# A change to a kernel

A Trainium2 kernel in Tile. Each change is traced through the code before it is run; then its result is given, and at the end why.

## The inputs

From the reference program:

~~~python
kernel_name = 'mk_adj_preln_d2_adj_512_f6270d'
def setup_inputs(seed: int = 0):
    np.random.seed(seed)
    _w = jnp.asarray
    def _rec_inputs():
        import jax
        import jax.numpy as jnp
        _gk = jax.random.key(seed)
        x = -0.0002928 + 1 * jax.random.normal(jax.random.fold_in(_gk, 1), (4096, 512), jnp.float32)
        _a = jax.random.bernoulli(jax.random.fold_in(_gk, 2), 0.00390625, (4096, 4096))
        _a = jnp.logical_or(_a, jnp.swapaxes(_a, -1, -2))
        _a = jnp.logical_or(_a, jnp.eye(4096, dtype=bool))
        _af = _a.astype(jnp.float32)
        _af = _af * jax.random.uniform(jax.random.fold_in(_gk, 3), (4096, 4096), jnp.float32, 0.05, 1)
        adj = _af
        return x, adj
    x, adj = _rec_inputs()
    def _L0_gnn_setup():
        import jax, jax.numpy as jnp
        import numpy as np
        N = 8192
        DIN = 512
        DOUT = 512
        key = jax.random.key(seed)
        k1, k2, k3 = jax.random.split(key, 3)
        x = jax.random.normal(k1, (N, DIN), dtype=jnp.float32)
        adj = jax.random.uniform(k2, (N, N), dtype=jnp.float32)
        W = jax.random.normal(k3, (DIN, DOUT), dtype=jnp.float32) * (1.0 / np.sqrt(DIN))
        b = jnp.zeros((DOUT,), dtype=jnp.float32)
        return {'x': x, 'adj': adj, 'W': W, 'b': b}
    _L0_gnn_all = _L0_gnn_setup()
    _L0_gnn_in = {k: v for k, v in _L0_gnn_all.items() if k in ('W', 'b', )}
    del _L0_gnn_all
    def _L1_gnn_setup():
        import jax, jax.numpy as jnp
        import numpy as np
        ALPHA = 0.2
        NEG_INF = -1000000000000.0
        key = jax.random.key(seed)
        k1, k2, k3, k4, k5 = jax.random.split(key, 5)
        N, F = (4096, 512)
        inp = jax.random.normal(k1, (N, F), dtype=jnp.float32)
        adj = jax.random.randint(k2, (N, N), 0, 2).astype(jnp.float32)
        W = jax.random.normal(k3, (F, F), dtype=jnp.float32) * (1.414 / np.sqrt(F))
        a = jax.random.normal(k4, (2 * F, 1), dtype=jnp.float32) * 0.05
        wtrans = jax.random.normal(k5, (2 * F, F), dtype=jnp.float32) * (1.414 / np.sqrt(1.5 * F))
        return {'inp': inp, 'adj': adj, 'W': W, 'a': a, 'wtrans': wtrans}
    _L1_gnn_all = _L1_gnn_setup()
    _L1_gnn_in = {k: v for k, v in _L1_gnn_all.items() if k in ('W', 'a', 'wtrans', )}
    del _L1_gnn_all
    return {
        "x": x,
        "adj": adj,
        "L0_gnn_W": _L0_gnn_in["W"],
        "L0_gnn_b": _L0_gnn_in["b"],
        "L1_gnn_W": _L1_gnn_in["W"],
        "L1_gnn_a": _L1_gnn_in["a"],
        "L1_gnn_wtrans": _L1_gnn_in["wtrans"],
    }
~~~

## The kernel

This version passes the check below. Parts that the changes do not touch are left out, as marked.

~~~python
from contextlib import ExitStack
from functools import partial
import concourse.bass as bass
import concourse.tile as tile
from concourse import bass_isa, mybir
from concourse._compat import with_exitstack
F32 = mybir.dt.float32
U8 = mybir.dt.uint8
U16 = mybir.dt.uint16
I32 = mybir.dt.int32
BF16 = mybir.dt.bfloat16
AF = mybir.ActivationFunctionType
ALU = mybir.AluOpType
AX = mybir.AxisListType
PSUM = bass.MemoryType.PSUM
DRAM = bass.MemoryType.DRAM
P = 128
IB = 512
GROUPS = ((26, 6), (16, 4), (20, 4), (0, 4), (4, 4), (8, 4), (12, 4), (24, 2))
EARLY = {(24, 2): (2,), (12, 4): (3,), (8, 4): (4,)}
PAIR0 = 16
Y_PARTS = (8, 11, 13)
T_PARTS = (7, 9)
EPS = 1e-5
ALPHA = 0.2
NEG = -1e12
RB = 64
NE = 8
CAPS = (168, 144, 168)
SHARES = (0.24, 0.163, 0.24)
NTAB = 8
CHUNKS = (8, 6, 8)
ROW_T = 512
ROW_W = 516
ROW = 644
MAXS = 40.0
TINY = 2.0**-110
def dense_layer1(
    tc, adj_t, wtrans, out, x1_dram, table, s_all, t_all, ident, ones, load_adj_t, bank
):
    nc = tc.nc
    N, F = out.shape
    NJ, NB, NT, FC = N // P, N // IB, IB // P, F // P
    NP = NJ // 2
    QJ, QR = NJ // NE, N // NE + 1
    nm = {}
    run_max = {}
    with tc.tile_pool(name="inp", bufs=1) as inp_pool, tc.tile_pool(
        name="nm_even", bufs=1
    ) as nm_even, tc.tile_pool(name="nm_odd", bufs=1) as nm_odd, tc.tile_pool(
        name="ain1", bufs=2
    ) as ain, tc.tile_pool(name="mrow", bufs=1) as mrow, tc.tile_pool(
        name="q", bufs=2
    ) as qpool, tc.tile_pool(name="wt", bufs=1) as wt_pool, tc.tile_pool(
        name="rows", bufs=1
    ) as rows, tc.tile_pool(name="tmp", bufs=1) as tmp, tc.tile_pool(
        name="p", bufs=3
    ) as p_pool, tc.tile_pool(name="u", bufs=1) as u_pool, tc.tile_pool(
        name="work1", bufs=1
    ) as work, tc.tile_pool(name="small1", bufs=2) as small:
        nt_all = small.tile([P, NJ], F32, tag="nt_all", name="nt_all", bufs=1)
        nc.vector.tensor_scalar(nt_all, t_all, -1.0, None, ALU.mult)
        t02_all = small.tile([P, NJ], F32, tag="t02_all", name="t02_all", bufs=1)
        nc.vector.tensor_scalar(t02_all, t_all, ALPHA, None, ALU.mult)
        inp = []
        for j in range(NJ):
            h = inp_pool.tile([P, F], F32, tag=f"inp{j}", name=f"inp{j}")
# ... lines 68 to 70 left out
        def make_mask(pool, b, jp, at):
            m = pool.tile([P, 2, IB], U8, tag=f"nm{jp}", name=f"nm{b}_{jp}")
            nc.vector.tensor_scalar(m, at, 0.0, None, ALU.is_le)
            nm[b, jp] = m
        def fold_max(b, j):
            m = nm[b, j // 2][:, j % 2, :]
            if j == 0:
                run_max[b] = [
                    mrow.tile([P, IB], F32, tag=f"run{g}", name=f"run{g}_{b}") for g in range(2)
                ]
            for g, bias in enumerate((t_all, nt_all)):
                r = run_max[b][g]
                q = r if j == 0 else qpool.tile([P, IB], F32, tag="q", name=f"q{b}_{j}_{g}")
                nc.scalar.activation(q, m, AF.Identity, bias=bias[:, j : j + 1], scale=NEG)
                if j:
                    nc.vector.tensor_tensor(r, r, q, ALU.max)
        wt_sb = wt_pool.tile([P, 2 * FC, F], F32, name="wt_sb")
        nc.scalar.dma_start(out=wt_sb, in_=wtrans.rearrange("(c p) f -> p c f", p=P))
        row = {}
        def max_unit(b, jp):
            at = load_adj_t(ain, b, jp)
            make_mask(nm_odd if b % 2 else nm_even, b, jp, at)
            for jj in range(2):
                fold_max(b, 2 * jp + jj)
        def make_rows(b):
            def tile_of(pool, tag):
                return pool.tile([P, IB], F32, tag=tag, name=f"{tag}_{b}")
            s_ps = bank(f"s_ps{b}")
            for it in range(NT):
                k = b * NT + it
                s_bc = small.tile([P, P], F32, tag="s_bc", name=f"s_bc{k}")
# ... lines 102 to 127 left out
        def weights_tile(b, g, j):
            a_row, b_row = row[b][g]
            p = p_pool.tile([P, IB], F32, tag="p", name=f"p{b}_{g}_{j}")
# ... lines 131 to 145 left out
        def inverse_sums(b, g, total):
# ... lines 147 to 155 left out
            rl = small.tile([P, NT], F32, tag=f"rl{g}", name=f"rl{b}_{g}")
# ... lines 157 to 160 left out
        def finish1(b, u, rl0, total1):
            rl = (rl0, inverse_sums(b, 1, total1))
            for it in range(NT):
                j = b * NT + it
                x1 = work.tile([P, F], F32, tag="x1", name=f"x1_{j}")
# ... lines 166 to 176 left out
                y = work.tile([P, F], F32, tag="y", name=f"y1_{j}", bufs=1)
# ... lines 178 to 181 left out
                e = work.tile([P, F], F32, tag="e", name=f"e{j}")
# ... lines 183 to 191 left out
        for b in range(NB):
            u, total, rl0 = {}, {}, None
            for g in range(2):
                acc = [bank(f"u{b}_{g}_{c}") for c in range(FC)]
                total[g] = small.tile([P, IB], F32, tag=f"tot{g}", name=f"tot{b}_{g}", bufs=1)
# ... lines 197 to 220 left out
                u[g] = u_pool.tile([P, FC, IB], F32, tag=f"u{g}", name=f"u_sb{b}_{g}")
# ... lines 222 to 241 left out
):
    nc = tc.nc
    N, F = x.shape
    NJ = N // P
    NP = NJ // 2
    FC = F // P
    RC = N // 4
    NR = N // RB
    NH = NR // 4
    EN = N // NE
    EJ = NJ // NE
    ER = EN + 1
    NC = sum(CHUNKS)
    FIRST = CHUNKS[0] * P
    MID = (CHUNKS[0] + CHUNKS[1]) * P
    LEN = NC * P
    STR = LEN + 2 * P
    RPT = NR // NTAB
    TT = RPT * RB // P
    late0, n_late = GROUPS[-1]
    tab0 = PAIR0 // TT
    LOFF = (0, CAPS[0], CAPS[0] + CAPS[1])
    sbuf = partial(tc.tile_pool, reuse_waits="tile")
    const = ctx.enter_context(sbuf(name="const", bufs=1))
    ps = ctx.enter_context(tc.tile_pool(name="ps", bufs=8, space=PSUM))
    dram = ctx.enter_context(tc.tile_pool(name="dram", bufs=1, space=DRAM))
    def bank(name):
        return ps.tile([P, 512], F32, tag="ps", name=name)
    ones = const.tile([P, P], F32, name="ones")
    nc.vector.memset(ones, 1.0)
    ident = const.tile([P, P], F32, name="ident")
    with sbuf(name="init", bufs=1) as init:
        column = init.tile([P, P], F32, name="column")
# ... lines 275 to 282 left out
    ident16 = const.tile([P, P], BF16, name="ident16")
    nc.gpsimd.tensor_copy(ident16, ident)
    d_all = const.tile([P, NJ], F32, name="d_all")
    s_all = const.tile([P, NJ], F32, name="s_all")
    t_all = const.tile([P, NJ], F32, name="t_all")
    base = const.tile([P, 1], F32, name="base")
    nc.vector.tensor_copy(base, line[:, 0:1])
    eighth = const.tile([P, 1], F32, name="eighth")
    nc.vector.memset(eighth, 0.0)
    for e in range(1, NE):
        step = const.tile([P, 1], F32, tag="step", name=f"step{e}")
# ... lines 294 to 296 left out
    sign = const.tile([P, 1], F32, name="sign")
    nc.gpsimd.memset(sign[:RB, :], 1.0)
    nc.gpsimd.memset(sign[RB:, :], -1.0)
    off = [const.tile([NH, NE, 3], I32, name=f"off{g}") for g in range(2)]
    idx = [const.tile([P, NH, NC], I32, name=f"idx{g}") for g in range(2)]
    count = const.tile([P, 2, 3], F32, name="count")
    listed = const.tile([P, 2, 3], F32, name="listed")
    room = [const.tile([NH, 1], F32, name=f"room{g}") for g in range(2)]
    x1_dram = [dram.tile([P, F], F32, tag=f"x1d{j}", name=f"x1d{j}") for j in range(NJ)]
    table = [
        dram.tile([NE * ER, ROW], I32, tag=f"table{g}", name=f"table{g}") for g in range(NTAB)
    ]
    s_dram = dram.tile([N], F32, tag="sd", name="sd")
    wa_dram = dram.tile([2, F], F32, tag="wad", name="wad")
    lst_dram = [dram.tile([NH * STR, 1], I32, tag=f"ld{g}", name=f"ld{g}") for g in range(2)]
    def rows_of(g, e):
        return table[g][e * ER : e * ER + EN, :].rearrange("(k p) c -> p k c", p=P)
    def load_adj_t(pool, b, jp):
        at = pool.tile([P, 2, IB], F32, tag="ain", name=f"at{b}_{jp}")
        nc.sync.dma_start(
            out=at,
            in_=adj_t[jp * 2 * P : (jp + 1) * 2 * P, b * IB : (b + 1) * IB].rearrange(
                "(c p) i -> p c i", p=P
            ),
        )
        return at
    steps = [(c, r) for c in range(3) for r in range(CAPS[c] // 8)]
    def place(c, n, side):
        p = SHARES[c]
        return (n + side * 8 * (n * (1 - p)) ** 0.5) / p
    def window(n):
        c, r = steps[n]
        lo = max(8 * r, int(place(c, 8 * r, -1)) // 8 * 8) if r else 0
        return min(lo, EN - 64), min(EN, int(place(c, 8 * r + 8, 1)) // 8 * 8 + 8)
    def list_round(keys, lst, n):
        c, r = steps[n]
        lo, hi = window(n)
        top = lst[:, LOFF[c] + 8 * r : LOFF[c] + 8 * r + 8]
        nc.vector.max(top, keys[:, c, lo:hi])
        if r + 1 < CAPS[c] // 8:
            nc.vector.match_replace(keys[:, c, lo:hi], top, keys[:, c, lo:hi], 0.0)
    def count_listed(g, c, lst):
        one = make_pool.tile([P, EN], F32, tag="flag16", name=f"listed{g}_{c}")[:, : CAPS[c]]
        nc.vector.tensor_scalar(
            one, lst[:, LOFF[c] : LOFF[c] + CAPS[c]], 0.0, None, ALU.is_gt
        )
        nc.vector.tensor_reduce(listed[:, g, c : c + 1], one, AX.X, ALU.add)
    def table_rows(g, c, lst):
        li = make_pool.tile([P, CAPS[c]], I32, tag=f"li{c}", name=f"li{g}_{c}")
        src = lst[:, LOFF[c] : LOFF[c] + CAPS[c]]
        nc.vector.tensor_scalar(li, src, -1.0, base, ALU.mult, ALU.add)
        return li
    def join(g, li, n):
        c, e = n // NE, n % NE
        return nc.gpsimd.indirect_dma_start(
            out=lst_dram[g][:, :],
            out_offset=bass.IndirectOffsetOnAxis(ap=off[g][:, e, c : c + 1], axis=0),
            in_=li[e * NH : (e + 1) * NH, :],
            in_offset=None,
        )
    def deal(g):
        src = lst_dram[g].rearrange("(b n) o -> b (n o)", n=STR)
        k = 0
        for n in CHUNKS:
            nc.gpsimd.dma_start(
                out=idx[g][:, :, k : k + n],
                in_=src[:, k * P : (k + n) * P].rearrange("b (p k) -> p b k", k=n),
            )
            k += n
    def mean_var(pool, xt, name, pin):
        st = pool.tile([P, 6], F32, tag="st", name=f"st{name}")
        i = nc.vector.bn_stats(st, xt)
        if pin:
            tc.keep_in_program_order(i)
        mv = pool.tile([P, 2], F32, tag="mv", name=f"mv{name}")
        nc.vector.bn_aggr(mv, st)
        return mv
    others = [g for g in range(NTAB) if g != tab0]
    def put_row(queue, g, j, h):
        return queue.dma_start(
            out=rows_of(g, j // EJ)[:, j % EJ, :ROW_W], in_=h.bitcast(I32)
        )
    def gather(gt, n, a):
        c = sum(CHUNKS[:a])
        for k in range(CHUNKS[a]):
            nc.gpsimd.indirect_dma_start(
                out=gt[:, k, :],
                out_offset=None,
                in_=table[2 * n // RPT],
                in_offset=bass.IndirectOffsetOnAxis(
                    ap=idx[n // NH][:, n % NH, c + k : c + k + 1], axis=0
                ),
            )
    def scores(s, z, t):
        n = z.shape[1]
        return nc.vector.tensor_tensor(
            z, t.to_broadcast([P, n, RB]), s.unsqueeze(1).to_broadcast([P, n, RB]), ALU.add
        )
    def exps(z, p, bound=False):
        nc.vector.scalar_tensor_tensor(z, z, ALPHA, z, ALU.mult, ALU.max)
        if bound:
            nc.vector.tensor_scalar(z, z, 2 * MAXS, -2 * MAXS, ALU.min, ALU.max)
        for g in range(2):
            nc.scalar.activation(p[:, :, g, :], z, AF.Exp, scale=(1.0, -1.0)[g])
    def mask_out(r, p, mask):
        m = mask[:, :, r % RPT * RB : (r % RPT + 1) * RB]
        for g in range(2):
            e = p[:, :, g, :]
            nc.vector.scalar_tensor_tensor(e, m, 0.0, e, ALU.is_gt, ALU.mult)
    def tree(pool, r, q, half, tag="tree", bufs=3):
        t = pool.tile([P, half, 2 * RB], F32, tag=tag, name=f"tree{r}", bufs=1)
        nc.vector.tensor_tensor(t, q[:, :half], q[:, half : 2 * half], ALU.add)
        while half > 2:
            n = half // 2
            nc.vector.tensor_tensor(t[:, :n], t[:, :n], t[:, half - n : half], ALU.add)
            half -= n
        total = pool.tile([P, 2 * RB], F32, tag="total", name=f"total{r}", bufs=bufs)
        nc.vector.tensor_tensor(total, t[:, 0], t[:, 1], ALU.add)
        return total
    def inverse_sums(pool, r, total):
        cs = bank(f"cs{r}")
        nc.tensor.matmul(cs[:, 0:1], total, ones[:, 0:1], start=True, stop=True)
        rl = pool.tile([P, 1], F32, tag="rl", name=f"rl{r}")
        nc.vector.reciprocal(rl, cs[:, 0:1])
        nc.vector.tensor_tensor(rl, rl, sign, ALU.mult)
        return rl
    def turn_u(r, u, ut):
        tp = ps.tile([P, FC, 2, RB], F32, tag="ps", name=f"tp{r}")
        for c in range(FC):
            nc.tensor.transpose(
                tp[:, c].rearrange("p g i -> p (g i)"), u[:, c * P : (c + 1) * P], ident
            )
        for g in range(2):
            nc.scalar.copy(ut[:, g, :, (r % 2) * RB : (r % 2 + 1) * RB], tp[:, :, g, :])
    late_mask = ctx.enter_context(sbuf(name="late_mask", bufs=1, side="right"))
    late_m = late_mask.tile([P, EJ, TT * P], U8, name="late_m")
    with sbuf(name="y0", bufs=1) as y_pool, sbuf(name="wa", bufs=1) as wa_pool, sbuf(name="bits", bufs=4) as bits_pool, sbuf(name="small0", bufs=4) as small, ExitStack() as rest, ExitStack() as lists:
        list_pool = lists.enter_context(sbuf(name="list", bufs=1, side="right"))
        rank = list_pool.tile([P, EN], F32, name="rank")
# ... lines 436 to 438 left out
        before = list_pool.tile([P, NE + 1, NH], F32, name="before")
# ... lines 440 to 444 left out
        start = list_pool.tile([NH, 1], F32, name="start")
# ... lines 446 to 448 left out
        flags = [list_pool.tile([P, EJ * NE, 2 * NH], BF16, name=f"flags{g}") for g in range(2)]
        keys, lst = {}, {}
        b_bc = wa_pool.tile([P, F], F32, name="b_bc")
        wa_bc = [wa_pool.tile([P, F], F32, tag=f"wa{g}", name=f"wa{g}") for g in range(2)]
        y_tiles = {}
        for k in (2, 1, 0):
            y_tiles[k] = y_pool.tile([P, Y_PARTS[k] * F], F32, tag=f"y{k}", name=f"y{k}")
        xs, hx_t, ars, parts, y0, xrs = {}, {}, {}, {}, {}, {}
        masks, marking = {}, []
        def make_keys(g):
            bits = make_pool.tile([P, 2, EJ * NE, NH], BF16, tag="flag16", name=f"flag16_{g}")
            kp = ps.tile([P, 2, EN], BF16, tag="ps", name=f"kp{g}")
            for a in range(2):
                nc.vector.tensor_scalar(bits[:, a], flags[g][:, :, a::2], 0.0, None, ALU.is_gt)
                for k in range(EJ):
                    nc.tensor.transpose(
                        kp[:, a, k * P : (k + 1) * P],
                        bits[:, a, k * NE : (k + 1) * NE].rearrange("p e b -> p (e b)"),
                        ident16,
                    )
            keys[g] = make_pool.tile([P, 3, EN], F32, tag="keys", name=f"keys{g}")
            lst[g] = make_pool.tile([P, sum(CAPS)], F32, tag="lst", name=f"lst{g}")
            key, cnt = keys[g], count[:, g]
            for a in range(2):
                nc.vector.tensor_tensor(key[:, 2 * a], kp[:, a], rank, ALU.mult)
            nc.vector.tensor_tensor(key[:, 1], key[:, 0], kp[:, 1], ALU.mult)
            for a in range(2):
                nc.vector.tensor_tensor(key[:, 2 * a], key[:, 2 * a], key[:, 1], ALU.subtract)
            one = make_pool.tile([P, EN], F32, tag="flag16", name=f"one{g}")
            for c in range(3):
                nc.vector.tensor_scalar(one, key[:, c], 0.0, None, ALU.is_gt)
                nc.vector.tensor_reduce(cnt[:, c : c + 1], one, AX.X, ALU.add)
        def make_places(g):
            cnt = count[:, g]
            o_ps = ps.tile([NH, NE + 1, 4], F32, tag="ps", name=f"o_ps{g}")
            for e in range(NE + 1):
                nc.tensor.matmul(o_ps[:, e, 0:3], before[:, e, :], cnt, start=True, stop=True)
            o = make_pool.tile([NH, NE, 3], F32, tag="o", name=f"o{g}")
            tot = make_pool.tile([NH, 4], F32, tag="tot", name=f"tot{g}")
            nc.vector.tensor_copy(tot[:, 0:3], o_ps[:, NE, 0:3])
            begin = make_pool.tile([NH, 3], F32, tag="begin", name=f"begin{g}")
# ... lines 490 to 504 left out
        def load_bias(ln_pool):
            b_row = ln_pool.tile([1, F], F32, tag="b_row", name="b_row", bufs=1)
            nc.scalar.dma_start(out=b_row, in_=b0)
            nc.gpsimd.partition_broadcast(b_bc, b_row)
        def load_weights(ln_pool):
            a_sb = small.tile([P, 2 * FC], F32, tag="a_sb", name="a_sb", bufs=1)
            tc.keep_in_program_order(nc.scalar.dma_start(out=a_sb, in_=a_cols))
            w1t = []
            for c in range(FC):
                w1t.append(ln_pool.tile([P, F], F32, tag="w1t", name=f"w1t{c}", bufs=FC))
                tc.keep_in_program_order(
                    nc.scalar.dma_start(out=w1t[c], in_=w1_t[c * P : (c + 1) * P, :])
                )
            return a_sb, w1t
        def weight_rows(ln_pool, a_sb, w1t):
            wp = bank("wa_ps")
            for c in range(FC):
                nc.tensor.matmul(
                    wp[0:2, :], a_sb[:, c::FC], w1t[c], start=c == 0, stop=c == FC - 1
                )
            row = ln_pool.tile([2, F], F32, tag="wa_row", name="wa_row", bufs=1)
            nc.scalar.copy(row, wp[0:2, :])
            nc.scalar.dma_start(out=wa_dram, in_=row)
            for g in range(2):
                nc.scalar.dma_start(out=wa_bc[g], in_=wa_dram[g].partition_broadcast(P))
        def normalize(out, xt, name, pin=False):
            mv = mean_var(small, xt, name, pin)
            r = small.tile([P, 2], F32, tag="rr", name=f"rr{name}")
            nc.vector.tensor_scalar(r[:, 0:1], mv[:, 1:2], EPS, None, ALU.add)
            nc.vector.reciprocal(r[:, 0:1], r[:, 0:1])
            nc.scalar.activation(r[:, 0:1], r[:, 0:1], AF.Sqrt)
            nc.vector.scalar_tensor_tensor(
                r[:, 1:2], mv[:, 0:1], -1.0, r[:, 0:1], ALU.mult, ALU.mult
            )
            nc.scalar.activation(out, xt, AF.Relu, bias=r[:, 1:2], scale=r[:, 0:1])
        def load_x(x_pool, queue, j):
            xs[j] = x_pool.tile([P, F], F32, tag="xt", name=f"xt{j}")
            queue.dma_start(out=xs[j], in_=x[j * P : (j + 1) * P, :])
        def turn_x(ln_pool, j, pin=False):
            hx = ln_pool.tile([P, F], F32, tag="hx", name=f"hx{j}", bufs=2)
            normalize(hx, xs.pop(j), f"a{j}", pin)
            tp = bank(f"tx{j}")
            for c in range(FC):
                i = nc.tensor.transpose(
                    tp[:, c * P : (c + 1) * P], hx[:, c * P : (c + 1) * P], ident
                )
                if pin:
                    tc.keep_in_program_order(i)
            hx_t[j] = ln_pool.tile([P, F], F32, tag="hx_t", name=f"hx_t{j}", bufs=4)
            nc.vector.tensor_copy(hx_t[j], tp)
        def load_adj(ain, j):
            ars[j] = []
            for c in range(4):
                ar = ain.tile([P, RC], F32, tag="ain", name=f"ar{j}_{c}")
                nc.sync.dma_start(
                    out=ar, in_=adj[j * P : (j + 1) * P, c * RC : (c + 1) * RC]
                )
                ars[j].append(ar)
        def sum_adj(j, pin):
            part = parts[j] = small.tile([P, 4], F32, tag="part", name=f"part{j}")
            for c, ar in enumerate(ars.pop(j)):
                if c != 1:
                    i = nc.scalar.activation(ar, ar, AF.Identity, accum_out=part[:, c : c + 1])
                else:
                    i = nc.vector.tensor_reduce(part[:, c : c + 1], ar, AX.X, ALU.add)
                if pin:
                    tc.keep_in_program_order(i)
        def project(w0_sb, j):
            yp = bank(f"yp{j}")
            for c in range(FC):
                nc.tensor.matmul(
                    yp,
                    hx_t[j][:, c * P : (c + 1) * P],
                    w0_sb[:, c, :],
                    start=c == 0,
                    stop=c == FC - 1,
                )
            return yp
        def scale(yp, j):
            rs = small.tile([P, 2], F32, tag="rs", name=f"rs{j}")
# ... lines 585 to 596 left out
        def pack(pool, i0, j0, at, pin=False):
# ... lines 598 to 602 left out
            elif k == 0:
                masks[i0] = pool.tile([P, EJ, w], U8, tag="m", name=f"m{i0}_{j0}")
# ... lines 605 to 613 left out
            if k + nj == EJ:
                for t in range(i0 // TT, (i0 + w // P - 1) // TT + 1):
                    a, b = max(i0, t * TT), min(i0 + w // P, (t + 1) * TT)
                    c = late0 % EJ + n_late if late else 0
                    nc.gpsimd.dma_start(
                        out=rows_of(t, e)[
                            :, c:, ROW_W + (a - t * TT) * P // 4 : ROW_W + (b - t * TT) * P // 4
                        ],
                        in_=masks[i0][:, c:, (a - i0) * P : (b - i0) * P].bitcast(I32),
                    )
                marking.append(partial(
                    nc.vector.tensor_reduce,
                    flags[half].rearrange("p (k e) b -> p k e b", e=NE)[:, :, e, r : r + w // RB],
                    m.bitcast(I32).rearrange("p c (b w) -> p c b w", w=RB // 4),
                    AX.X,
                    ALU.max,
                ))
        def mark():
            while marking:
                tc.keep_in_program_order(marking.pop(0)())
        def load_xr(j):
            xrs[j] = xin.tile([P, F], F32, tag="xr", name=f"xr{j}")
            nc.gpsimd.dma_start(out=xrs[j], in_=x[j * P : (j + 1) * P, :])
        def affine(y, acc, j):
            nc.vector.scalar_tensor_tensor(y, acc, d_all[:, j : j + 1], b_bc, ALU.mult, ALU.add)
            return y
        def new_y(work, j, k):
            if k < 0:
                return work.tile([P, F], F32, tag="y", name=f"y{j}", bufs=4)
            if k == 0:
                spare.append(make_pool.tile([P, 3, F], F32, tag="keys", name="spare"))
            return spare[0][:, k]
        def evict(i0, acc, work, _):
            return {
                i0 + k: affine(new_y(work, i0 + k, k - 3), a, i0 + k) for k, a in enumerate(acc)
            }
        def join_blocks(i0, n, acc, work, new_w):
            ys = {}
            for x in range(n // 2):
                p16, p23, p45, p7 = acc[x]
                j0, j1 = i0 + x, i0 + n // 2 + x
                ys[j0], ys[j1] = y, v = [new_y(work, j, -1) for j in (j0, j1)]
                w = new_w(f"w{j0}")[:, :H]
                nc.scalar.copy(y[:, :H], p16[:, :H])
                nc.vector.tensor_tensor(w, p16[:, H:], y[:, :H], ALU.add)
                nc.vector.tensor_tensor(y[:, H:], p45[:, H:], w, ALU.add)
                def first(p23=p23, y=y):
                    nc.vector.tensor_tensor(y, p23, y, ALU.add)
                def second(p7=p7, w=w, p45=p45, v=v):
                    two = "p (a f) -> p a f"
                    nc.vector.tensor_tensor(w, p7, w, ALU.add)
                    nc.vector.tensor_tensor(
                        v.rearrange(two, a=2),
                        p45.rearrange(two, a=2),
                        w.unsqueeze(1).to_broadcast([P, 2, H]),
                        ALU.add,
                    )
# ... lines 671 to 682 left out
        def finish0(work, j, y, h, prod):
            xt = xrs.pop(j)
            nc.vector.scalar_tensor_tensor(y, y, 0.0, xt, ALU.max, ALU.add)
            nc.gpsimd.dma_start(out=x1_dram[j], in_=y)
            nc.gpsimd.memset(h[:, ROW_T + 1 :], 0.0)
            normalize(h[:, :F], y, f"b{j}")
            def dot(g, vec):
                nc.vector.scalar_tensor_tensor(
                    prod(f"prod{j}_{g}"), h[:, :F], 1.0, wa_bc[g], ALU.mult, ALU.mult, accum_out=vec
                )
            dot(1, h[:, ROW_T : ROW_T + 1])
            put_row(nc.gpsimd, tab0, j, h)
            if late0 <= j < late0 + n_late:
                put_row(nc.sync, 0, j, h)
            elif GROUPS[-2][0] <= j < sum(GROUPS[-2]):
                puts.extend(partial(put_row, nc.sync, g, j, h) for g in others)
            else:
                for g in others:
                    put_row(nc.scalar, g, j, h)
            dot(0, s_all[:, j : j + 1])
            nc.vector.tensor_copy(t_all[:, j : j + 1], h[:, ROW_T : ROW_T + 1])
        def spread_s(i0, n):
            rows = bank(f"s_ps{i0}")
            nc.tensor.matmul(rows[:n, :P], s_all[:, i0 : i0 + n], ident, start=True, stop=True)
            row = small.tile([6, P], F32, tag="s_row", name=f"s_row{i0}", bufs=1)
            nc.scalar.copy(row[:n], rows[:n, :P])
            nc.scalar.dma_start(
                out=s_dram[i0 * P : (i0 + n) * P].rearrange("(k p) -> k p", p=P), in_=row[:n]
            )
        def load_at(pool, i0, n, j0, nj):
            at = pool.tile([P, nj, n * P], F32, tag="at", name=f"at{i0}_{j0}")
            nc.sync.dma_start(
                out=at,
                in_=adj_t[j0 * P : (j0 + nj) * P, i0 * P : (i0 + n) * P].rearrange(
                    "(c p) i -> p c i", p=P
                ),
            )
            return at
        def multiply(acc, j, at, between=None):
            for it, a in enumerate(acc):
                if between and it == len(acc) // 2:
                    between()
                nc.tensor.matmul(
                    a, at[:, 0, it * P : (it + 1) * P], y0[j], start=j == 0, stop=j == NJ - 1
                )
        H = F // 2
        ty = {}
        def sum_y(jp):
            k = 0 if jp < T_PARTS[0] else 1
            t = ty[jp] = t_tiles[k][:, jp - k * T_PARTS[0]]
            ya, yb = y0[2 * jp], y0[2 * jp + 1]
            sub = partial(nc.vector.tensor_tensor, op=ALU.subtract)
            sub(t[:, 1], yb[:, H:], ya[:, H:])
            sub(ya[:, H:], ya[:, H:], ya[:, :H])
            sub(t[:, 0], yb[:, H:], ya[:, H:])
            sub(t[:, 2], yb[:, :H], t[:, 0])
        def blocks_of(at, n):
            return at.rearrange("p (q c) (h w) -> p q c h w", c=2, h=2)
        def sum_at(pool, at, n, name):
            a = blocks_of(at, n)
            q, w = a.shape[1], a.shape[4]
            t = pool.tile([P, 4, q, w], F32, tag="sums", name=name)
            op = nc.vector.tensor_tensor
            op(t[:, 0], a[:, :, 0, 1], a[:, :, 1, 1], ALU.add)
            op(t[:, 1], t[:, 0], a[:, :, 0, 0], ALU.subtract)
            op(t[:, 2], a[:, :, 0, 0], a[:, :, 0, 1], ALU.subtract)
            op(t[:, 3], a[:, :, 1, 0], t[:, 1], ALU.subtract)
            return t
# ... lines 751 to 753 left out
            def product(x, out, left, right, first, final=False):
                i = nc.tensor.matmul(
                    out,
                    left[:, x * P : (x + 1) * P],
                    right,
                    start=jp == 0 and first,
                    stop=jp == NP - 1 and (final or not first),
                )
                if jp == 0:
                    tc.keep_in_program_order(i)
            def seventh(x):
                product(x, acc[x][3], t[:, 2, q], s[:, 1], x == 0, x + 1 == n // 2)
# ... lines 766 to 780 left out
        with sbuf(name="w0", bufs=1) as w0_pool, sbuf(name="ain", bufs=9) as ain, sbuf(name="xs", bufs=5) as x_pool, sbuf(name="at6", bufs=5) as at_pool, sbuf(name="bits6", bufs=3) as bits6, sbuf(name="ln", bufs=3) as ln_pool:
            dummy = ain.tile([P, RC], F32, tag="ain", name="dummy")
# ... lines 783 to 788 left out
            zero = ain.tile([P, RC], F32, tag="ain", name="zero")
# ... lines 790 to 799 left out
            w0_sb = w0_pool.tile([P, FC, F], F32, name="w0_sb")
# ... lines 801 to 807 left out
            warm = small.tile([P, 1], F32, tag="warm", name="warm0", bufs=1)
# ... lines 809 to 820 left out
            for j in range(NJ):
# ... lines 822 to 833 left out
                if j == NJ - 2:
                    weight_rows(ln_pool, *vectors)
                turn = partial(turn_x, ln_pool, j + 3, j < 2) if j < NJ - 3 else None
                multiply(acc, j, ats[j], turn)
                if j + 1 < NJ:
                    scale(yps.pop(j + 1), j + 1)
                pack(bits6, i0, j, ats.pop(j), j < 2)
                mark()
        pending = (GROUPS[0], partial(evict, i0, acc))
        listing, joining, spare = [], [], []
        puts = []
        def make_lists(g):
            make_keys(g)
            def rows_and_joins(c):
                count_listed(g, c, lst[g])
                li = table_rows(g, c, lst[g])
                joining.extend(partial(join, g, li, m) for m in range(c * NE, (c + 1) * NE))
                if c == 2:
                    joining.append(partial(deal, g))
            for n, (c, r) in enumerate(steps):
                listing.append(partial(list_round, keys[g], lst[g], n))
                if n == 5:
                    listing.append(partial(make_places, g))
                if r + 1 == CAPS[c] // 8:
                    listing.append(partial(rows_and_joins, c))
        def judge():
            ok = small.tile([P, 8], F32, tag="ok", name="ok", bufs=1)
# ... lines 861 to 868 left out
            for g, vec in enumerate((s_all, t_all)):
                sq = small.tile([P, NJ], F32, tag="sq", name=f"sq{g}", bufs=1)
# ... lines 871 to 875 left out
            all_ok = small.tile([P, 1], F32, tag="all_ok", name="all_ok", bufs=1)
# ... lines 877 to 881 left out
            verdict = const.tile([1, 1], I32, name="verdict")
            tc.keep_in_program_order(nc.vector.tensor_copy(verdict, ok_ps[0:1, 0:1]))
            return verdict
        def group(b, work, at_pool, sum_pool, step, prod, n_h=2):
# ... lines 886 to 891 left out
            def prepare(jp):
                if 2 * jp % nj == 0:
                    ats[jp] = load_at(at_pool, i0, n, 2 * jp, nj)
                    sums[jp] = sum_at(sum_pool, ats[jp], n, f"sums{i0}_{jp}")
                else:
                    ats[jp], sums[jp] = ats[jp - 1], sums[jp - 1]
                if b == 1:
                    sum_y(jp)
# ... lines 900 to 903 left out
            for jp in range(NP):
# ... lines 905 to 920 left out
                if jp < pn:
                    j = order[jp]
                    h = work.tile([P, ROW_W], F32, tag="h", name=f"h{j}", bufs=n_h)
# ... lines 924 to 935 left out
        for k in (1, 0):
            t_tiles[k] = t_pool.tile([P, T_PARTS[k], 3, H], F32, tag=f"t{k}", name=f"t{k}")
        xin = rest.enter_context(sbuf(name="xin", bufs=2))
        make_pool = lists.enter_context(sbuf(name="make", bufs=1))
        with sbuf(name="work0", bufs=2) as work, sbuf(name="sums", bufs=3) as sum_pool, sbuf(name="at", bufs=6) as at_pool:
            def prod(name):
                return work.tile([P, F], F32, tag="q", name=name, bufs=1)
            for b in range(1, len(GROUPS) - 1):
                def step(jp):
                    if jp == 2 and b in (3, 5):
                        make_lists((1, 0)[b == 5])
                    for _ in range((2, 3)[b == 6] if jp != 2 else 0):
                        if listing:
                            listing.pop(0)()
                    if joining:
                        joining.pop(0)()
# ... lines 952 to 958 left out
        late_h = late.tile([P, n_late, ROW_W], F32, name="late_h")
        ut0 = late.tile([P, 2, FC, P], F32, name="ut0")
        s_pair = late.tile([P, P], F32, name="s_pair")
        with sbuf(name="work2", bufs=2) as work, sbuf(name="sums2", bufs=2) as sum_pool, sbuf(name="at2", bufs=4) as at_pool, sbuf(name="scratch", bufs=1) as scratch, sbuf(name="pair", bufs=1) as pair:
            gts, ps0, totals, u0 = {}, {}, {}, {}
            blocks = (2 * PAIR0 + 1, 2 * PAIR0)
            n_block = CHUNKS[0] + CHUNKS[1]
            def row_tile(name):
                return bits_pool.tile([P, 4 * F], U8, tag="m", name=name).bitcast(F32)
            def gather0(a):
                if a < 2:
                    k = 1 - a
                    gt = y_pool.tile([P, Y_PARTS[k] * F], F32, tag=f"y{k}", name=f"g0_{a}")
                else:
                    gt = t_pool.tile([P, T_PARTS[0] * 3 * H], F32, tag="t0", name=f"g0_{a}")
                gt = gt[:, : CHUNKS[a] * ROW].bitcast(I32)
                gts[a] = gt.rearrange("p (k c) -> p k c", c=ROW)
                gather(gts[a], PAIR0, a)
            def parts0(r):
                a = r % 2
                return (gts[a], 0, CHUNKS[a]), (gts[a + 1], CHUNKS[a], CHUNKS[a + 1])
            def s_of0(r):
                return s_pair[:, r % 2 * RB : (r % 2 + 1) * RB]
            def weights0(r):
                nk = sum(CHUNKS[r % 2 : r % 2 + 2])
                z = scratch.tile([P, nk, RB], F32, tag="z", name=f"z{r}")
                p = ps0[r] = pair.tile([P, nk + n_late, 2, RB], F32, name=f"p{r}")
                for gt, k, n in parts0(r):
                    scores(s_of0(r), z[:, k : k + n], gt[:, :, ROW_T : ROW_T + 1].bitcast(F32))
                exps(z, p[:, :nk], bound=True)
                for gt, k, n in parts0(r):
                    mask_out(r, p[:, k : k + n], gt[:, :, ROW_W:].bitcast(U8))
                q = p[:, :nk].rearrange("p k g c -> p k (g c)")
                totals[r] = tree(scratch, r, q, nk // 2, "z", 2)
            def late_weights0(r):
                p, total = ps0[r][:, n_block : n_block + n_late], totals[r]
                z = row_tile(f"zl{r}")[:, : n_late * RB].rearrange("p (k c) -> p k c", c=RB)
                tc.keep_in_program_order(
                    scores(s_of0(r), z, late_h[:, :, ROW_T : ROW_T + 1])
                )
                exps(z, p, bound=True)
                k = late0 % EJ
                mask_out(r, p, late_m[:, k : k + n_late])
                for k in range(n_late):
                    q = p[:, k].rearrange("p g c -> p (g c)")
                    nc.vector.tensor_tensor(total, total, q, ALU.add)
# ... lines 1005 to 1018 left out
            def late_product0(r):
# ... lines 1020 to 1028 left out
                u = xin.tile([P, F], F32, tag="xr", name=f"us{r}")
                nc.scalar.activation(u, u0[r], AF.Copy, scale=rl)
                turn_u(r, u, ut0)
            def step(jp):
# ... lines 1033 to 1044 left out
                if jp == NP - 1:
                    for put in puts:
                        tc.keep_in_program_order(put())
                    weights0(blocks[1])
                    warm = small.tile([P, 1], F32, tag="warm", name="warm2", bufs=1)
                    tc.keep_in_program_order(
                        nc.scalar.activation(warm, ones[:, 0:1], AF.Sqrt)
                    )
            group(len(GROUPS) - 1, work, at_pool, sum_pool, step, row_tile, 4)
            k = late0 % EJ
            nc.gpsimd.dma_start(
                out=rows_of(tab0, late0 // EJ)[:, k : k + n_late, ROW_W:],
                in_=late_m[:, k : k + n_late].bitcast(I32),
            )
            product0(blocks[0], hi=n_block - 5)
            for j, y in pending[1](work, row_tile).items():
                finish0(work, j, y, late_h[:, j - late0], row_tile)
            verdict = judge()
            product0(blocks[0], lo=n_block - 5)
# ... lines 1064 to 1069 left out
    def sparse_layer1():
        with ExitStack() as pools:
            def pool(name, bufs):
                return pools.enter_context(sbuf(name=name, bufs=bufs))
            slots = ((0, 0), (1, 0), (1, 2), (1, 1), (0, 1), (0, 2))
# ... lines 1075 to 1077 left out
            warm = small.tile([P, 1], F32, tag="warm", name="warm", bufs=1)
            nc.scalar.activation(warm, sign, AF.Exp)
            wt_sb = wt_pool.tile([P, 2 * FC, F], F32, name="wt_sb")
            s_pool = pool("s", 2)
            gath, wgt, us, uts, srow = {}, {}, {}, {PAIR0: ut0}, {}
            def load_s(k):
                srow[k] = s_pool.tile([P, 4 * P], F32, tag="s", name=f"s{k}")
                return nc.sync.dma_start(
                    out=srow[k], in_=s_dram[4 * k * P : 4 * (k + 1) * P].partition_broadcast(P)
                )
            def gather1(n, a):
                k = pairs.index(n)
                gt = g_pools[k % 2, a].tile([P, CHUNKS[a], ROW], I32, tag="g", name=f"g{a}_{n}")
                gather(gt, n, a)
                gath.setdefault(n, []).append(gt)
                if a == 2 and 0 < k < 6:
                    mark = small.tile([P, 1], I32, tag="mark", name=f"mark{n}", bufs=1)
                    i = nc.gpsimd.tensor_copy(mark, gt[:, CHUNKS[a] - 1, 0:1])
                    tc.keep_in_program_order(i)
            def parts(r):
                t = gath[r // 2][r % 2 : r % 2 + 2]
                return (t[0], 0, t[0].shape[1]), (t[1], t[0].shape[1], t[1].shape[1])
            def weights(r):
                nk = sum(CHUNKS[r % 2 : r % 2 + 2])
                z = tmp.tile([P, nk, RB], F32, tag="z", name=f"z{r}", bufs=1)
                p = p_pool.tile([P, nk, 2, RB], F32, tag="p", name=f"p{r}")
                s = srow[r // 8][:, r % 8 * RB : (r % 8 + 1) * RB]
                for gt, k, n in parts(r):
                    scores(s, z[:, k : k + n], gt[:, :, ROW_T : ROW_T + 1].bitcast(F32))
                    if r in first:
                        exps(z[:, k : k + n], p[:, k : k + n])
                        mask_out(r, p[:, k : k + n], gt[:, :, ROW_W:].bitcast(U8))
                if r not in first:
                    exps(z, p)
                    for gt, k, n in parts(r):
                        mask_out(r, p[:, k : k + n], gt[:, :, ROW_W:].bitcast(U8))
                wgt[r] = (p, tree(small, r, p.rearrange("p k g c -> p k (g c)"), nk // 2))
            def product(r):
                p, total = wgt.pop(r)
                rl = None if r in first else inverse_sums(small, r, total)
                u = bank(f"u{r}")
                nk = p.shape[1]
                for gt, k0, n in parts(r):
                    for k in range(n):
                        nc.tensor.matmul(
                            u,
                            p[:, k0 + k].rearrange("p g c -> p (g c)"),
                            gt[:, k, :F].bitcast(F32),
                            start=k0 + k == 0,
                            stop=k0 + k == nk - 1,
                        )
                rl = rl or inverse_sums(small, r, total)
                us[r] = work.tile([P, F], F32, tag="us", name=f"us{r}")
                nc.scalar.activation(us[r], u, AF.Copy, scale=rl)
            def turn(r):
                if r % 2 == 0:
                    uts[r // 2] = ut_pool.tile([P, 2, FC, P], F32, tag="ut", name=f"ut{r // 2}")
                turn_u(r, us.pop(r), uts[r // 2])
            def finish1(j):
                ut = uts.pop(j)
                x1 = work.tile([P, F], F32, tag="x1", name=f"x1_{j}")
                nc.sync.dma_start(out=x1, in_=x1_dram[j])
                po = bank(f"o1_{j}")
                for g in range(2):
                    for c in range(FC):
                        nc.tensor.matmul(
                            po,
                            ut[:, g, c, :],
                            wt_sb[:, g * FC + c, :],
                            start=g == 0 and c == 0,
                            stop=g == 1 and c == FC - 1,
                        )
                e = work.tile([P, F], F32, tag="eo", name=f"eo{j}", bufs=1)
                nc.vector.tensor_scalar(e, po, 0.0, None, ALU.min)
                nc.scalar.activation(e, e, AF.Exp)
                y = work.tile([P, F], F32, tag="y", name=f"y1_{j}", bufs=1)
                nc.vector.scalar_tensor_tensor(y, po, 0.0, x1, ALU.max, ALU.add)
                nc.vector.scalar_tensor_tensor(e, e, -1.0, y, ALU.add, ALU.add)
                nc.sync.dma_start(out=out[j * P : (j + 1) * P, :], in_=e)
            pairs = [(PAIR0 + n) % (NR // 2) for n in range(1, NR // 2)]
            order = [r for n in pairs for r in (2 * n, 2 * n + 1)]
            first = order[:4]
            later = [*range(tab0 + 1, NTAB), *range(1, tab0)]
            wanted = list(dict.fromkeys(r // 8 for r in order))
            for _ in range(2):
                tc.keep_in_program_order(load_s(wanted.pop(0)))
            for a in range(3):
                gather1(pairs[0], a)
            tc.keep_in_program_order(
                nc.sync.dma_start(out=wt_sb, in_=wtrans.rearrange("(c p) f -> p c f", p=P))
            )
            for a in range(3):
# ... lines 1170 to 1172 left out
            for k, r in enumerate(order):
                product(r)
                if k < n_late * len(later):
                    g, m = later[k // n_late], k % n_late
                    tc.keep_in_program_order(put_row(nc.scalar, g, late0 + m, late_h[:, m]))
                if k + 4 - k % 2 < len(order):
                    for a in ((0,), (1, 2))[k % 2]:
                        gather1(order[k + 4 - k % 2] // 2, a)
                if k + 2 < len(order):
                    weights(order[k + 2])
                    if wanted and order[k + 2] % 8 == 7:
                        load_s(wanted.pop(0))
                if k:
                    turn(order[k - 1])
                if k == 2:
                    finish1(PAIR0)
                if k % 2 and k > 1:
                    finish1(order[k - 3] // 2)
            turn(order[-1])
            finish1(order[-1] // 2)
    go = nc.values_load(
        verdict[0:1, 0:1],
        min_val=0,
        max_val=P,
        skip_runtime_bounds_check_because="a sum of 128 zeros and ones",
    )
    with tc.If(go == P) as branch:
        sparse_layer1()
    with branch.Else():
        dense_layer1(
            tc, adj_t, wtrans, out, x1_dram, table[0], s_all, t_all, ident, ones, load_adj_t, bank
        )
def kernel(x, adj, L0_gnn_W, L0_gnn_b, L1_gnn_W, L1_gnn_a, L1_gnn_wtrans):
    import numpy as np
    import concourse.bacc as bacc
    from concourse.bass_utils import run_bass_kernel_spmd
    n, f = x.shape
    arrays = {
        "in_x": x,
        "in_adj": adj,
        "in_adj_t": adj.T,
        "in_w0": L0_gnn_W,
        "in_b0": L0_gnn_b.reshape(1, f),
        "in_w1_t": L1_gnn_W.T,
        "in_a": L1_gnn_a.reshape(-1, P).T,
        "in_wtrans": L1_gnn_wtrans,
    }
    arrays = {k: np.ascontiguousarray(v) for k, v in arrays.items()}
    nc = bacc.Bacc("TRN2", target_bir_lowering=False, num_devices=1)
    args = [
        nc.dram_tensor(k, v.shape, mybir.dt.from_np(v.dtype), kind="ExternalInput").ap()
        for k, v in arrays.items()
    ]
    args.append(nc.dram_tensor("out", (n, f), F32, kind="ExternalOutput").ap())
    with tile.TileContext(nc) as tc:
        gcn_gat_kernel(tc, *args)
    r = run_bass_kernel_spmd(nc, [arrays], core_ids=[0])
    return r.results[0]["out"]
~~~

## The check

Each version is built for the chip and then run in the instruction-level simulator with its race detector on. The run must end, and the outputs must be finite and agree with the reference within bounds. A version can fail by a data race, a semaphore race, a deadlock, NaN or inf, wrong values, a read of memory that it has not written, or a refusal by the build. The simulator fills memory that was never written with NaN and refuses most reads of bytes that still belong to an earlier tile. Tile gives a tile its slot at its first write; tiles of one tag take their slots in the order in which the code first writes them, while other ready work may be reordered; a deadlock over slots is found when the kernel is built. The race detector takes semaphore waits and drains, with what follows from them, as order. Queue order serves between TensorE's matmuls and transposes, except in the row-tile case below; on another engine it does not order a compute instruction's write after an earlier compute instruction's read, whatever the distance. It also counts as data races, when nothing orders them, two engines on one PSUM bank and 32-partition quadrant, reads included; two matmuls from different row tiles of one tiling mode into one bank and quadrant; and two Pool instructions in which different Q7 cores both read or both write the same 16 partitions, the cores being counted from each operand's start partition. A wait on an engine's compute instruction covers its earlier compute instructions. Most reads of SBUF or PSUM bytes last written under another tensor's name are refused, padding included.

## Change 1, to the kernel above

~~~diff
--- before.py
+++ after.py
@@ -376,6 +376,10 @@
         return queue.dma_start(
             out=rows_of(g, j // EJ)[:, j % EJ, :ROW_W], in_=h.bitcast(I32)
         )
+    def pause(pool, gt):
+        mark = pool.tile([P, 1], I32, tag="mark", name="mark", bufs=1)
+        i = nc.gpsimd.tensor_copy(mark, gt[:, gt.shape[1] - 1, 0:1])
+        tc.keep_in_program_order(i)
     def gather(gt, n, a):
         c = sum(CHUNKS[:a])
         for k in range(CHUNKS[a]):
@@ -633,7 +637,7 @@
                 tc.keep_in_program_order(marking.pop(0)())
         def load_xr(j):
             xrs[j] = xin.tile([P, F], F32, tag="xr", name=f"xr{j}")
-            nc.gpsimd.dma_start(out=xrs[j], in_=x[j * P : (j + 1) * P, :])
+            nc.sync.dma_start(out=xrs[j], in_=x[j * P : (j + 1) * P, :])
         def affine(y, acc, j):
             nc.vector.scalar_tensor_tensor(y, acc, d_all[:, j : j + 1], b_bc, ALU.mult, ALU.add)
             return y
@@ -654,7 +658,7 @@
                 j0, j1 = i0 + x, i0 + n // 2 + x
                 ys[j0], ys[j1] = y, v = [new_y(work, j, -1) for j in (j0, j1)]
                 w = new_w(f"w{j0}")[:, :H]
-                nc.scalar.copy(y[:, :H], p16[:, :H])
+                nc.vector.tensor_copy(y[:, :H], p16[:, :H])
                 nc.vector.tensor_tensor(w, p16[:, H:], y[:, :H], ALU.add)
                 nc.vector.tensor_tensor(y[:, H:], p45[:, H:], w, ALU.add)
                 def first(p23=p23, y=y):
@@ -692,11 +696,7 @@
                 )
             dot(1, h[:, ROW_T : ROW_T + 1])
             put_row(nc.gpsimd, tab0, j, h)
-            if late0 <= j < late0 + n_late:
-                put_row(nc.sync, 0, j, h)
-            elif GROUPS[-2][0] <= j < sum(GROUPS[-2]):
-                puts.extend(partial(put_row, nc.sync, g, j, h) for g in others)
-            else:
+            if all(not j0 <= j < j0 + n for j0, n in GROUPS[-2:]):
                 for g in others:
                     put_row(nc.scalar, g, j, h)
             dot(0, s_all[:, j : j + 1])
@@ -841,7 +841,6 @@
                 mark()
         pending = (GROUPS[0], partial(evict, i0, acc))
         listing, joining, spare = [], [], []
-        puts = []
         def make_lists(g):
             make_keys(g)
             def rows_and_joins(c):
@@ -974,6 +973,8 @@
                 gt = gt[:, : CHUNKS[a] * ROW].bitcast(I32)
                 gts[a] = gt.rearrange("p (k c) -> p k c", c=ROW)
                 gather(gts[a], PAIR0, a)
+                if a == 2:
+                    pause(small, gts[a])
             def parts0(r):
                 a = r % 2
                 return (gts[a], 0, CHUNKS[a]), (gts[a + 1], CHUNKS[a], CHUNKS[a + 1])
@@ -1043,8 +1044,6 @@
                     gather0(0)
                     weights0(blocks[0])
                 if jp == NP - 1:
-                    for put in puts:
-                        tc.keep_in_program_order(put())
                     weights0(blocks[1])
                     warm = small.tile([P, 1], F32, tag="warm", name="warm2", bufs=1)
                     tc.keep_in_program_order(
@@ -1090,10 +1089,8 @@
                 gt = g_pools[k % 2, a].tile([P, CHUNKS[a], ROW], I32, tag="g", name=f"g{a}_{n}")
                 gather(gt, n, a)
                 gath.setdefault(n, []).append(gt)
-                if a == 2 and 0 < k < 6:
-                    mark = small.tile([P, 1], I32, tag="mark", name=f"mark{n}", bufs=1)
-                    i = nc.gpsimd.tensor_copy(mark, gt[:, CHUNKS[a] - 1, 0:1])
-                    tc.keep_in_program_order(i)
+                if (k, a) in ((0, 1), (1, 0)) or a == 2 and 0 < k < 6:
+                    pause(small, gt)
             def parts(r):
                 t = gath[r // 2][r % 2 : r % 2 + 2]
                 return (t[0], 0, t[0].shape[1]), (t[1], t[0].shape[1], t[1].shape[1])
@@ -1157,7 +1154,12 @@
             pairs = [(PAIR0 + n) % (NR // 2) for n in range(1, NR // 2)]
             order = [r for n in pairs for r in (2 * n, 2 * n + 1)]
             first = order[:4]
-            later = [*range(tab0 + 1, NTAB), *range(1, tab0)]
+            later = [*range(tab0 + 1, NTAB), *range(tab0)]
+            def copy_rows(g, j, n):
+                r = j // EJ * ER + j % EJ * P
+                return nc.sync.dma_start(
+                    out=table[g][r : r + n * P, :ROW_W], in_=table[tab0][r : r + n * P, :ROW_W]
+                )
             wanted = list(dict.fromkeys(r // 8 for r in order))
             for _ in range(2):
                 tc.keep_in_program_order(load_s(wanted.pop(0)))
@@ -1172,9 +1174,9 @@
             weights(order[1])
             for k, r in enumerate(order):
                 product(r)
-                if k < n_late * len(later):
-                    g, m = later[k // n_late], k % n_late
-                    tc.keep_in_program_order(put_row(nc.scalar, g, late0 + m, late_h[:, m]))
+                if 0 < k <= len(later):
+                    for j, n in GROUPS[-2:]:
+                        tc.keep_in_program_order(copy_rows(later[k - 1], j, n))
                 if k + 4 - k % 2 < len(order):
                     for a in ((0,), (1, 2))[k % 2]:
                         gather1(order[k + 4 - k % 2] // 2, a)
@@ -1200,7 +1202,7 @@
         sparse_layer1()
     with branch.Else():
         dense_layer1(
-            tc, adj_t, wtrans, out, x1_dram, table[0], s_all, t_all, ident, ones, load_adj_t, bank
+            tc, adj_t, wtrans, out, x1_dram, table[tab0], s_all, t_all, ident, ones, load_adj_t, bank
         )
 def kernel(x, adj, L0_gnn_W, L0_gnn_b, L1_gnn_W, L1_gnn_a, L1_gnn_wtrans):
     import numpy as np
~~~

### Trace

1. The hunks in order.
- New `pause(pool, gt)`: tag "mark", [P,1] I32, one slot; a Pool copy from the last chunk of a gather target, pinned.
- `load_xr`: queue changes from gpsimd to sync; tag "xr", 2 slots.
- `join_blocks`: the copy of `p16[:, :H]` moves from ScalarE to VectorE.
- `finish0`: rows of the last two groups now go only to `table[tab0]`.
- `puts = []` and its flush are removed.
- `gather0`: a pause after a == 2.
- `gather1`: pauses at (0,1) and (1,0), plus the old a == 2 cases.
- `later` now includes table 0; new `copy_rows` is DRAM to DRAM on sync.
- The main loop issues two copies for each of k = 1..7.
- The dense branch gets `table[tab0]`.

2. Constants. N = 4096, so NJ = 32, NR = 64, NH = 16, RPT = 8, TT = 4, EN = 512, EJ = 4, ER = 513, and tab0 = 16 // 4 = 4. `GROUPS[-2:]` is ((12,4),(24,2)); late0 = 24, n_late = 2.

3. Does `copy_rows` name the rows `put_row` wrote? `rows_of(g, e)` takes rows e*513 to e*513+511, split "(k p) c", so node tile j starts at row (j//4)*513 + (j%4)*128. For j = 12, r = 1539 and 512 rows run to 2050: exactly the four tiles of e = 3, short of the padding row 2051. For j = 24, r = 3078 and 256 rows cover tiles 24 and 25. The columns are `:ROW_W` = 516 on both sides, the extent of `put_row`. The indices match.

4. Are the source bytes written? `put_row(nc.gpsimd, tab0, j, h)` remains unconditional. `normalize(h[:, :F], ...)` fills 0..511, `dot(1, h[:, ROW_T : ROW_T + 1])` fills 512, and `nc.gpsimd.memset(h[:, ROW_T + 1 :], 0.0)` fills the rest. All 516 words of tiles 12..15 and 24, 25 are in `table[4]` before the branch in program order. Mask columns from 516 up still come from `pack` and the late mask write, so the copy neither needs nor overwrites them.

5. Does a gather read another table before its copy? `table[2 * n // RPT]` is table n // 4. `gather0` uses pair 16, table 4. `pairs` runs 17, 18, 19 (table 4), then 20 (table 5). `later` = [5, 6, 7, 0, 1, 2, 3].
At k = 0 there is no copy; the gather is for order[4]//2 = 19, table 4. At k = 1 both copies into table 5 are issued, then the remaining chunks of 19. At k = 2 table 6 is copied, then pair 20 chunk 0 reads table 5, after its copies. Pair 24 (table 6) is index 7, so it starts at k = 10; its copy was k = 2. Pair 28 (table 7) starts at k = 18; copy k = 3. Pair 0 (table 0) is index 15, order 30, k = 26; copy k = 4. Pair 12 (table 3) is index 27, k = 50; copy k = 7. The range `0 < k <= len(later)` takes all seven once. Every read follows its writer in the code.

6. That is issue order on different queues; is it completion order? The Trainium skill's DMA page says neither queue nor engine orders a DMA reading what an earlier one wrote, only its completion semaphore. Both accesses go through the tracked tile `table[g]`, sliced from its own handle, so the dependency from copy to gather is visible to the framework, which generates the wait. The same holds for `put_row` into table 4 before the copy.

7. Is the DMA legal? Both sides are I32, with 2064 contiguous bytes per row and 512 or 256 rows. There is no cast, so sync is permitted. The outer dimension divides into 16 engines, about 32 row descriptors each, far below 65,535. Source and destination are different tables, since `later` omits 4.

8. Did anyone use the removed writes before the branch? The dense branch formerly took `table[0]`, which would now lack 12..15, 24 and 25; its argument is now `table[tab0]`, which holds all 32 tiles in the same shape. Part of the dense loading code is left out, but the parameter is the same kind of tile. The judge code is partly left out and its printed lines name no table. Flushing `puts` only held `h` tiles longer; their slots now free sooner.

9. `pause` operands. `gts[a]` is [P, CHUNKS[a], ROW] after the rearrange and `gt` in `gather1` is the same shape, so `gt.shape[1] - 1` is the last chunk, just written by the final indirect DMA of `gather`. SBUF to SBUF, I32 to I32, on Pool: legal. All marks start at partition 0, so core k writes the same 16 partitions each time. Could the repeated name "mark" be refused? The printed kernel already repeats names, such as "wt_sb" and `x1_{j}` in both branches, and the marks of each pool share one tag and slot with no reader.

10. Can a pinned pause deadlock Pool? In the prologue, (0,1), (0 < k, a = 2) and (1,0) wait only for gathers into first-use tiles, whose inputs precede the branch. The pause in `gather0(2)` waits for the gather into tag "t0", which waits for earlier readers of `t_tiles[0]` on TensorE and VectorE, and for table 4 rows put earlier. The step that calls it is partly left out. No printed product depends on a later Pool instruction: x loads have left that queue, and the memsets feed only `finish0`, not the multiplications. No cycle appears.

11. `load_xr` on sync: a load waiting for an "xr" slot sits before later `load_at` transfers. The slot is freed by `finish0`, through `xt = xrs.pop(j)`, for an earlier j whose accumulators come from a group already loaded. It does not need a later sync transfer. The shared tag's order of first writes is unchanged in code.

12. VectorE copy from PSUM: one PSUM fp32 input and an SBUF output. The next add takes `p16[:, H:]` from PSUM and `y` from SBUF, again one PSUM input. The read after write within VectorE needs a semaphore by the skill's VectorE page; it is a tracked tile dependency. The bank now has fewer engines on it.

13. Space: one 4-byte-per-partition tag, padded to 32 bytes, is added to `small0`; "mark" already existed in the sparse branch. Names: j and n in the new loop shadow nothing the inner functions take freely in the printed lines.

14. Weighing. No fault was found. The riskiest access is the gather of table 5 at k = 2 over rows from `copy_rows` at k = 1; `if 0 < k <= len(later):`, placed before the gather, closes it. Unseen positions of `gather0(2)` and the small space growth leave some doubt. The forecast is that the check passes.

Verdict before the run: it passes the check (chance of passing: 84 in 100).

### Result

The version passed the check.

## Why change 1 passed

A near version read memory that it had not written, or went out of bounds:

~~~text
RuntimeError: Attempt to read data for DRAM tensor table5_161 accessed memory that's partially uninitialized
~~~

From that version to this one:

~~~diff
--- before.py
+++ after.py
@@ -697,5 +697,5 @@
             dot(1, h[:, ROW_T : ROW_T + 1])
             put_row(nc.gpsimd, tab0, j, h)
-            if j < GROUPS[-2][0] or j >= late0 + n_late:
+            if all(not j0 <= j < j0 + n for j0, n in GROUPS[-2:]):
                 for g in others:
                     put_row(nc.scalar, g, j, h)
~~~

The change splits the work of filling the seven tables in `others`. `finish0` skips some tiles, and `copy_rows` must later supply exactly those from `table[tab0]`. The rule comes from the code: the tiles skipped must equal the tiles copied.

`GROUPS[-2:]` is `(12, 4), (24, 2)`, so `for j, n in GROUPS[-2:]` copies tiles 12 to 15, 24 and 25. The line `if all(not j0 <= j < j0 + n for j0, n in GROUPS[-2:]):` skips the same six. `put_row(nc.gpsimd, tab0, j, h)` is unconditional, so the source rows exist. Each copy also precedes its table's first gather: table 5 is copied at k = 1, and pair 20 is gathered at k = 2.

The near version tested `j < GROUPS[-2][0] or j >= late0 + n_late`, which is j < 12 or j >= 26. It skipped 12 to 25 as if the two groups adjoined. Tiles 16 to 23, rows 2052 to 2563 and 2565 to 3076, were then neither put nor copied. Table 5 is the first of `later` to be gathered, which fits the message's "partially uninitialized" for `table5_161`. The message names no reading instruction; the likely reader is the gather of pair 20.

On a chip. No chip run of this version is shown, and a pass in the simulator leaves that open.

The trace in hindsight. The forecast was right. Step 3's row ranges and step 5's copy-before-gather order carry it. Neither asks whether tiles 16 to 23 still reach the other tables, where the near version failed; step 8's "12..15, 24 and 25" only implies it.

Step 7 says "about 32 row descriptors each" of both copies: 512 rows over 16 engines give 32, but 256 rows give 16. Still far below 65,535.

Step 10 rested partly on left-out lines of `step`, and its prologue argument reaches only k = 1 of the pauses at a == 2, leaving k = 2 to 5 in the loop unargued. Step 9 leaned on repeated names elsewhere. The pass settles, for the build and simulator, the doubts over `gather0(2)`, the name "mark" and space.

To carry over. When a change skips some writes and fills the gap by a later copy, list both index sets with real numbers and confirm that they are equal. A single range test over groups that do not adjoin drops the indices between them.
